# A change to a kernel

A Trainium2 kernel in raw Bass. Each change is traced through the code before it is run; then its result is given, and at the end why.

## The inputs

From the reference program:

~~~python
kernel_name = 'mk_seq_preln_d1_jaxref_r8_dc0886'
_drawn_inputs = setup_inputs
def setup_inputs(seed: int=0):
    np.random.seed(seed)
    _w = jnp.asarray
    def _L0_attn_setup():
        import jax, jax.numpy as jnp
        import numpy as np
        B, L, D = (2, 256, 128)
        H, HD = (16, 64)
        LD = 32
        key = jax.random.key(seed)
        ks = jax.random.split(key, 6)
        s = lambda fan_in: 1.0 / np.sqrt(fan_in)
        x_bld = jax.random.normal(ks[0], (B, L, D), dtype=jnp.float32)
        Wq = jax.random.normal(ks[1], (D, H, HD), dtype=jnp.float32) * s(D)
        Wkv_down = jax.random.normal(ks[2], (D, LD), dtype=jnp.float32) * s(D)
        Wk_up = jax.random.normal(ks[3], (LD, H, HD), dtype=jnp.float32) * s(LD)
        Wv_up = jax.random.normal(ks[4], (LD, H, HD), dtype=jnp.float32) * s(LD)
        Wout = jax.random.normal(ks[5], (H, HD, D), dtype=jnp.float32) * s(H * HD)
        return {'x_bld': x_bld, 'Wq': Wq, 'Wkv_down': Wkv_down, 'Wk_up': Wk_up, 'Wv_up': Wv_up, 'Wout': Wout}
    _L0_attn_in = _L0_attn_setup()
    def _L0_ffn_setup():
        import jax, jax.numpy as jnp
        import numpy as np
        TEMPERATURE = 0.5
        CAPACITY_FACTOR = 1.25
        TOP_K = 1
        key = jax.random.key(seed)
        ks = jax.random.split(key, 5)
        B, S, D, H, E = (4, 256, 128, 256, 8)
        s = 0.02
        return {'x': jax.random.normal(ks[0], (B, S, D), jnp.float32), 'gate_w': jax.random.normal(ks[1], (E, D), jnp.float32) * s, 'gate_b': jnp.zeros((E,), jnp.float32), 'rms_w': jnp.ones((E,), jnp.float32), 'w1': jax.random.normal(ks[2], (E, D, H), jnp.float32) * s, 'b1': jnp.zeros((E, H), jnp.float32), 'w2': jax.random.normal(ks[3], (E, H, D), jnp.float32) * s, 'b2': jnp.zeros((E, D), jnp.float32)}
    _L0_ffn_in = _L0_ffn_setup()
    _d = {'L0_attn_x_bld': _L0_attn_in['x_bld'], 'L0_attn_Wq': _L0_attn_in['Wq'], 'L0_attn_Wkv_down': _L0_attn_in['Wkv_down'], 'L0_attn_Wk_up': _L0_attn_in['Wk_up'], 'L0_attn_Wv_up': _L0_attn_in['Wv_up'], 'L0_attn_Wout': _L0_attn_in['Wout'], 'L0_ffn_gate_w': _L0_ffn_in['gate_w'], 'L0_ffn_gate_b': _L0_ffn_in['gate_b'], 'L0_ffn_rms_w': _L0_ffn_in['rms_w'], 'L0_ffn_w1': _L0_ffn_in['w1'], 'L0_ffn_b1': _L0_ffn_in['b1'], 'L0_ffn_w2': _L0_ffn_in['w2'], 'L0_ffn_b2': _L0_ffn_in['b2']}
    _x0 = _d['L0_attn_x_bld']
    _d['L0_attn_x_bld'] = jax.random.normal(jax.random.fold_in(jax.random.key(seed), 1), (32, 256, 128), dtype=_x0.dtype)
    del _x0
    return _d
def setup_inputs(seed=0):
    import zlib
    import numpy as np
    out = dict(_drawn_inputs(seed))
    spreads = {'L0_ffn_gate_b': (0.0, 0.1),
     'L0_ffn_rms_w': (1.0, 0.2),
     'L0_ffn_b1': (0.0, 0.1),
     'L0_ffn_b2': (0.0, 0.1)}
    factors = {}
    for name, (base, spread) in spreads.items():
        noise = np.random.default_rng([zlib.crc32(name.encode()), seed]).standard_normal(out[name].shape)
        drawn = base * np.exp(spread * noise) if base else spread * noise
        out[name] = jnp.asarray(drawn.astype(out[name].dtype))
    for name, factor in factors.items():
        out[name] = (out[name] * factor).astype(out[name].dtype)
    return out
~~~

## The kernel

This version passes the check below. Parts that the changes do not touch are left out, as marked.

~~~python
import concourse.bass as bass
from concourse import mybir
from contextlib import ExitStack
def preln_block(nc, x, Wq, Wkv, Wk_up, Wv_up, Wout, gate_w, gate_b, rms_w, w1, b1, w2, b2, out):
    F32, F32R, BF16 = mybir.dt.float32, mybir.dt.float32r, mybir.dt.bfloat16
    ALU, ACT, AX = mybir.AluOpType, mybir.ActivationFunctionType, mybir.AxisListType
    B, L, D = x.shape
    _, H, HD = Wq.shape
    C = Wkv.shape[1]
    E, _, FH = w1.shape
    P = 128
    G = P // C
    NG = H // G
    QT = L // P
    NT = B * QT
    NBUF = 3
    PR = 6
    HC = E * FH // P
# ... lines 19 to 24 stand in the diff
    PG = G * L + G * P
    assert QT == 2 and D == P and B % NBUF == 2
    x_tiles = x.rearrange("b (s p) d -> p (b s) d", p=P)
    out_tiles = out.rearrange("b (s p) d -> p (b s) d", p=P)
    keep = ExitStack()
    with keep:
        def sem(name):
            return keep.enter_context(nc.semaphore(name))
        def sb(name, shape, dt=F32, ctx=keep):
            return ctx.enter_context(nc.sbuf_tensor(name, shape, dt))
        X = sb("X", [P, NT, D])
        stats = sb("stats", [P, NT, 6])
        mv = sb("mv", [P, NT, 2])
        std = sb("std", [P, NT])
        rstd = sb("rstd", [P, NT])
# ... lines 40 to 46 stand in the diff
        with ExitStack() as a:
# ... lines 48 to 54 stand in the diff
            q_lo = sb("q_lo", [P, NG, L], F32R, a)
            nmax = sb("nmax", [P, H, QT], F32, a)
            m_hi = sb("m_hi", [H * QT, P], F32R, a)
            m_lo = sb("m_lo", [H * QT, P], F32R, a)
            O = sb("O", [P, NG, L], F32, a)
            On = sb("On", [P, NG, L], F32, a)
            rden = sb("rden", [P, L], F32, a)
            rdb = sb("rdb", [P, NG, L], F32, a)
            wq_sb = Pr[0][:, 0:H * HD]
            wk_sb = Pr[1][0:C, 0:H * HD]
            wv_sb = Pr[2][0:C, 0:H * HD]
            wo_sb = Pr[3][:, 0:H * HD].rearrange("p (g o) -> p g o", o=D)
            wqT = Pr[4][:, 0:H * HD].rearrange("p (g d) -> p g d", d=D)
            wkvT = Pr[5][:, 0:H * C].rearrange("p (v g c) -> p v g c", v=2, c=C)
            wlat = sb("wlat", [P, 3, C], F32, a)
            A = sb("A", [P, H, C], F32, a)
            Wvo = sb("Wvo", [P, NG, D], F32, a)
# ... lines 72 to 83 stand in the diff
            q_stacked = [sem(f"q_stacked{i}") for i in range(NBUF)]
# ... lines 85 to 91 stand in the diff
                for u in range(NBUF):
                    step(u, 0, u, 3)
                with eng.Fori(1, B // NBUF - 1) as r:
                    for u in range(NBUF):
                        step(r * NBUF + u, r, u, 3)
                for i in range(B - 2 - NBUF, B):
                    step(i, i // NBUF, i % NBUF, min(3, B - 1 - i))
            def later(b, k):
                return not isinstance(b, int) or b >= k
            def turn(r, u, k):
                return r + (u + k) // NBUF, (u + k) % NBUF
            with nc.Block() as block:
                @block.sync
                def _(sp):
# ... lines 106 to 108 left out
                    sp.dma_start(X[:, 0:16, :], x_tiles[:, 0:16, :]).then_inc(x_in[0], 16)
                    sp.dma_start(wo_sb, Wout.rearrange("(g a) k o -> (a k) g o", a=2)).then_inc(wo_in, 16)
                    for n in range(1, 4):
                        sp.dma_start(X[:, 16 * n:16 * n + 16, :], x_tiles[:, 16 * n:16 * n + 16, :]).then_inc(x_in[n], 16)
                    sp.dma_start(w1_raw[:, :, :], w1.rearrange("e d f -> d e f")).then_inc(ffn_in, 16)
                    sp.dma_start(w2_sb[:, :, :], w2.rearrange("e (a p) d -> p (e a) d", p=P)).then_inc(ffn_in, 16)
                    def stack_q(b, r, u):
                        sp.wait_ge(q_lo_done, 2 * b + 2)
                        for j in range(G):
                            for k, src in enumerate((q_hi, q_lo, q_hi)):
                                sp.dma_start(Qs[u][k * C:(k + 1) * C, j::G, :].bitcast(F32),
                                             src[j * C:(j + 1) * C, :, :].bitcast(F32)).then_inc(q_stacked[u], 16)
# ... lines 121 to 131 left out
                        if ahead:
                            stack_m(i + 1, *turn(r, u, 1))
                    batches(sp, step)
                    sp.wait_ge(ffn_in, 32)
                @block.gpsimd
                def _(pool):
# ... lines 138 to 147 stand in the diff
                    pool.affine_select(out=one_t[:, :, :], in_=one_t[:, :, :], compare_op=ALU.is_ge, fill=0.0, base=0,
                                       pattern=[[-W, NG], [1, C]], channel_multiplier=0).then_inc(masks_set, 1)
                    pool.wait_ge(masks_set, 1)
                    pool.affine_select(out=one_t[:, :, :], in_=one_t[:, :, :], compare_op=ALU.is_ge, fill=0.0, base=W - 1,
# ... lines 152 to 167 stand in the diff
                        if later(b, 1):
                            pool.wait_ge(out_ready, b)
# ... lines 170 to 175 stand in the diff
                    batches(pool, step)
                    divide(B - 1)
                @block.scalar
                def _(act):
                    act.dma_start(wlat[:, 0, :], Wkv).then_inc(lat_in, 16)
                    act.dma_start(wlat[:, 1, :], Wkv).then_inc(lat_in, 16)
                    act.dma_start(wlat[:, 2, :], Wkv).then_inc(lat_in, 16)
                    act.wait_ge(wT_ready, 1)
                    act.activation(wqT, SB_[:, 0:2, :].rearrange("p a (g d) -> p (a g) d", d=D), ACT.Copy).then_inc(wT_copied, 1)
                    act.activation(wkvT, SB_[:, 2, :].rearrange("p (v g c) -> p v g c", v=2, c=C), ACT.Copy).then_inc(wT_copied, 1)
                    act.wait_ge(Awvo_ready, 1)
                    for s in range(2):
                        act.activation(A[:, :, :].rearrange("p (g a) c -> p g a c", a=2)[:, :, s, :],
                                       SA[:, s, 0:H // 2 * C].rearrange("p (g c) -> p g c", c=C),
                                       ACT.Copy, scale=float(HD) ** -0.5)
                    for j in range(G):
# ... lines 192 to 200 stand in the diff
                    def high_latents(b, u):
                        act.wait_ge(lat_ready, b + 1)
                        act.activation(Ls[u][0:KS, :], banks[0][0:KS, 0:L], ACT.Copy)
                        act.activation(Ln[u][:, :, :].rearrange("p s c -> p (s c)"), banks[0][:, L:L + QT * C],
                                       ACT.Copy).then_inc(lat_hi_done, 1)
                    def high_queries(b, before):
                        if before is not None:
                            act.wait_ge(q_stacked[before[1]], 16 * 3 * G * (before[0] + 1))
# ... lines 209 to 212 left out
                    def copy_o(b, t):
                        act.wait_ge(o_ready, NG * b + t + 1)
                        if later(b, 1):
                            act.wait_ge(on_done, b)
                        act.activation(O[:, t, :], banks[int(t != 1)][:, 0:L], ACT.Copy).then_inc(o_copied, 1)
                    def exps(b, t, u):
                        act.wait_ge(scoresT_ready, NG * b + t + 1)
                        if t >= 2 and later(b, 1):
# ... lines 221 to 227 stand in the diff
                    copy_xT(1)
                    high_latents(1, 1)
                    high_queries(1, (0, 0))
                    def step(i, r, u, ahead):
                        if ahead >= 2:
                            copy_xT(i + 2)
                        exps(i, 0, u)
                        if ahead >= 2:
                            high_latents(i + 2, (u + 2) % NBUF)
# ... lines 237 to 242 left out
                        exps(i, 3, u)
                        copy_o(i, 2)
                        copy_o(i, 3)
                    batches(act, step)
                @block.vector
                def _(dve):
# ... lines 249 to 265 stand in the diff
                        for s in range(QT):
                            n = bass.ds(b * QT + s, 1)
                            ins = dve.tensor_scalar(xn[:, s, :], X[:, n, :].rearrange("p o d -> p (o d)"),
                                                    mv[:, n, 0:1].rearrange("p o d -> p (o d)"), rstd[:, n],
                                                    ALU.subtract, ALU.mult)
                        ins.then_inc(xn_ready, 1)
                    def low_latents(b, u):
                        dve.wait_ge(lat_hi_done, b + 1)
                        dve.tensor_tensor(Ls[u][2 * C:KS, :], banks[0][2 * C:KS, 0:L], Ls[u][2 * C:KS, :].bitcast(F32),
# ... lines 275 to 281 left out
                    def maxima(b, t):
                        dve.wait_ge(scores_ready, NG * b + t + 1)
                        if t == 0 and later(b, 1):
                            dve.wait_ge(mT_ready, b)
                        dve.tensor_reduce(nmax[:, G * t:G * t + G, 0], SA[:, 0, :].rearrange("p (j k) -> p j k", k=P),
                                          axis=AX.X, op=ALU.max, negate=True)
                        dve.tensor_reduce(nmax[:, G * t:G * t + G, 1], SA[:, 1:3, :].rearrange("p a (j k) -> p (a j) k", k=L),
                                          axis=AX.X, op=ALU.max, negate=True).then_inc(max_done, 1)
                    def split_max(b, r, u):
                        dve.wait_ge(mT_ready, b + 1)
                        if later(b, 1):
# ... lines 293 to 297 left out
                    def invert_sums(b):
                        dve.wait_ge(d_ready, b + 1)
                        if later(b, 1):
                            dve.wait_ge(rdb_done, b)
                        dve.reciprocal(rden[:, :], banks[0][:, 0:L]).then_inc(rden_done, 1)
                    def spread_sums(b):
                        dve.wait_ge(rden_done, b + 1)
                        if later(b, 1):
                            dve.wait_ge(on_done, b)
                        dve.sem_inc(shuffles_begun, 1)
                        for t in range(NG):
                            ins = dve.stream_shuffle(rdb[:, t, :], rden[:, :], [C // NG * t] * 32)
                        ins.then_inc(rdb_done, 1)
                    def residual(b):
# ... lines 312 to 317 stand in the diff
                    for b in range(2):
                        low_latents(b, b)
                        low_queries(b)
                    normalize(2)
                    for t in range(NG):
                        maxima(0, t)
                    split_max(0, 0, 0)
                    def step(i, r, u, ahead):
                        if later(i, 1):
                            invert_sums(i - 1)
                        for t in range(NG):
                            if ahead:
                                maxima(i + 1, t)
                            if t == 0 and later(i, 1):
                                spread_sums(i - 1)
                            if t == 0 and ahead >= 2:
                                low_latents(i + 2, (u + 2) % NBUF)
                            if t == 1 and ahead >= 2:
                                low_queries(i + 2)
                        if later(i, 1):
# ... lines 338 to 343 stand in the diff
                    invert_sums(B - 1)
                    spread_sums(B - 1)
                    residual(B - 1)
                @block.tensor
                def _(pe):
                    pe.wait_ge(consts, 1)
                    pe.wait_ge(wq_in, 16)
                    for g in range(H // 2):
                        pe.transpose(SB_[:, g // 4, g % 4 * D:g % 4 * D + D], wq_sb[:, g * P:g * P + P], ident[:, :])
                    pe.wait_ge(wk_in, 32)
                    for v, w in enumerate((wk_sb, wv_sb)):
                        for g in range(H // 2):
                            at = (v * H // 2 + g) * C
                            ins = pe.transpose(SB_[:, 2, at:at + C], w[:, g * P:g * P + P], ident[0:C, 0:C])
# ... lines 358 to 360 left out
                    for h in range(H):
                        g, s = h // 2, h % 2
                        rows = slice(HD * s, HD * s + HD)
                        pe.matmul(SA[:, s, g * C:g * C + C], wqT[rows, g, :], wkvT[rows, 0, g, :], start=True, stop=True)
                    for h in range(H):
                        g, s, t, j = h // 2, h % 2, h // G, h % G
                        rows = slice(HD * s, HD * s + HD)
                        ins = pe.matmul(banks[s][C * j:C * j + C, t * D:t * D + D], wkvT[rows, 1, g, :], wo_sb[rows, g, :],
# ... lines 369 to 379 left out
                    def latents(b):
                        pe.wait_ge(xT_copied, b + 1)
                        pe.matmul(banks[0][0:KS, 0:L], wlat[:, :, :].rearrange("p k c -> p (k c)"), xnT[:, :], start=True, stop=True)
                        for s in range(QT):
                            ins = pe.matmul(banks[0][:, L + s * C:L + s * C + C], xnT[:, s * P:s * P + P], wlat[:, 0, :],
                                            start=True, stop=True)
                        ins.then_inc(lat_ready, 1)
                    def queries(b, k):
                        for t in range(2 * k, 2 * k + 2):
                            ins = pe.matmul(banks[1 - k][:, t % 2 * L:t % 2 * L + L],
                                            A[:, G * t:G * t + G, :].rearrange("p h c -> p (h c)"), xnT[:, :], start=True, stop=True)
                        ins.then_inc(q_ready, 1)
                    def scores(b, t, u):
                        pe.matmul(SA[:, 0, :], ident_b[:, :], mask[:, :, :].rearrange("p j k -> p (j k)"), start=True, stop=False,
                                  skip_group_check=True)
                        for a_ in range(2):
                            pe.matmul(SA[:, 1 + a_, :].rearrange("p (j k) -> p j k", k=L)[:, :, P:L], ident_b[:, :],
                                      mask[:, 0:2, :], start=True, stop=False, skip_group_check=True)
                        for j in range(G):
                            h = G * t + j
                            pe.matmul(SA[:, 0, j * P:j * P + P], Qs[u][0:KS, h, 0:P], Ls[u][0:KS, 0:P],
                                      start=False, stop=True, skip_group_check=True)
                            ins = pe.matmul(SA[:, 1 + j // 2, j % 2 * L:j % 2 * L + L], Qs[u][0:KS, h, P:L], Ls[u][0:KS, :],
                                            start=False, stop=True, skip_group_check=True)
                        ins.then_inc(scores_ready, 1)
                    def scores_T(b, t, u):
                        K = KS + 2
                        for a_ in range(2):
                            h = G * t + 2 * a_
                            pe.matmul(SB_[:, a_, :], Ls[u][0:K, 0:P], Qs[u][0:K, h:h + 2, :].rearrange("p h q -> p (h q)"),
                                      start=True, stop=True)
                        pe.matmul(SB_[:, 2, :], Ls[u][0:K, P:L], Qs[u][0:K, G * t:G * t + G, P:L],
                                  start=True, stop=True).then_inc(scoresT_ready, 1)
                    def parts(u, t):
                        p = Pr[(4 * u + t) % PR]
                        for j in range(G):
                            yield 0, j, p[:, j * L:j * L + L], slice(0, L)
                        for j in range(G):
                            yield 1, j, p[:, G * L + j * P:G * L + j * P + P], slice(P, L)
                    def weigh(b, t, u, bank):
                        pe.wait_ge(masked, NG * b + t + 1)
                        for s, j, p, q in parts(u, t):
                            ins = pe.matmul(bank[C * j:C * j + C, q], Ln[u][:, s, :], p, start=(s == 0), stop=(s == 1),
                                            skip_group_check=True)
# ... lines 424 to 433 stand in the diff
                        for s in range(QT):
                            for t in range(NG):
                                ins = pe.matmul(bank[:, s * D:s * D + D], On[:, t, s * P:s * P + P], Wvo[:, t, :],
                                                start=(t == 0), stop=(t == NG - 1))
                        ins.then_inc(out_ready, 1)
                    def transpose_max():
# ... lines 440 to 449 left out
                    pe.wait_ge(q_stacked[0], 16 * 3 * G)
                    for t in range(NG):
# ... lines 452 to 454 left out
                    pe.wait_ge(max_done, NG)
                    pe.wait_ge(q_lo_done, 4)
                    transpose_max()
                    def step(i, r, u, ahead):
                        r1, u1 = turn(r, u, 1)
                        for t in range(NG):
                            if ahead:
                                if t == 0:
                                    pe.wait_ge(q_stacked[u1], 16 * 3 * G * (r1 + 1))
                                pe.wait_ge(max_done, NG * (i + 1) + t)
                                scores(i + 1, t, u1)
                            if t == 0:
                                if later(i, 1):
# ... lines 468 to 471 left out
                            if t > 0 or later(i, 1):
                                pe.wait_ge(exp_done, NG * i + t)
# ... lines 474 to 476 left out
                            if t == 1 and ahead >= 2:
                                if later(i, 1):
                                    pe.wait_ge(o_copied, NG * i)
# ... lines 480 to 484 left out
                            if t == 2:
                                if ahead >= 2:
                                    pe.wait_ge(q_lo_done, 2 * i + 5)
                                else:
                                    pe.wait_ge(o_copied, NG * i)
# ... lines 490 to 493 left out
                            if t == 3:
                                pe.wait_ge(o_copied, NG * i + 1)
                                weigh(i, 2, u, banks[1])
                                pe.wait_ge(o_copied, NG * i + 2)
                                if later(i, 1):
                                    project(i - 1, banks[0])
                        pe.wait_ge(o_copied, NG * i + 3)
                        if ahead:
                            pe.wait_ge(max_done, NG * (i + 2))
                            transpose_max()
                        if later(i, 1):
# ... lines 505 to 512 left out
        with ExitStack() as f:
# ... lines 514 to 518 left out
            gw = sb("gw", [E, D], F32, f)
# ... lines 520 to 522 left out
            b2_rows = sb("b2_rows", [E, D], F32, f)
            ones = sb("ones", [E, P], F32, f)
            gate_bc = sb("gate_bc", [P, 2, E], F32, f)
            b2_bc = sb("b2_bc", [P, D], F32, f)
            mv2 = [sb(f"mv2_{u}", [P, CT, 2], F32, f) for u in range(2)]
            var_eps = sb("var_eps", [P, CT], F32, f)
            rstd2 = [sb(f"rstd2_{u}", [P, CT], F32, f) for u in range(2)]
            half = sb("half", [P, CT], F32, f)
            euler = sb("euler", [P, CT * E], F32, f)
            xn2 = sb("xn2", [P, CT, D], F32, f)
# ... lines 533 to 535 left out
            lg = sb("lg", [P, CT, E], F32, f)
            lg2 = sb("lg2", [P, CT, E], F32, f)
            ms = sb("ms", [P, CT], F32, f)
            rms = sb("rms", [P, CT], F32, f)
            z = sb("z", [P, CT, E], F32, f)
            ez = sb("ez", [P, CT, E], F32, f)
            zmax = sb("zmax", [P, CT], F32, f)
            g = sb("g", [P, CT], F32, f)
            norm = [sb(f"norm{u}", [P, CT], F32, f) for u in range(2)]
            y = [sb(f"y{u}", [P, CT, D], F32, f) for u in range(2)]
            bank_xT, bank_lg = SB_[:, 0, :], SB_[:, 1, :]
            b1_in, b1_done, gw_in, b2_in, f_consts = sem("b1_in"), sem("b1_done"), sem("gw_in"), sem("b2_in"), sem("f_consts")
            gwT_ready, w1h_done, w_done, gwh_done, bc_ready, bc_done = [sem(n_) for n_ in
                ("gwT_ready", "w1h_done", "w_done", "gwh_done", "bc_ready", "bc_done")]
            st2 = sb("st2", [P, CT, 6], F32, f)
            st2_done, aggrs_begun = sem("st2_done"), sem("aggrs_begun")
            fv = sem("fv")
            var_done, rstd2_done, xn2_done, xT2_ready, xhi_done, xlo_done = [sem(n_) for n_ in
# ... lines 554 to 561 stand in the diff
                    step(c, 0, c, True)
                with eng.Fori(1, NC // 2 - 1) as r:
                    for u in range(2):
                        step(2 * r + u, r, u, True)
                for c in range(NC - 2, NC):
                    step(c, c // 2, c % 2, c + 1 < NC)
            def after(c, k):
                return not isinstance(c, int) or c >= k
            with nc.Block() as block:
                @block.sync
                def _(sp):
# ... lines 573 to 577 left out
                    def step(c, r, u, more):
                        sp.wait_ge(y_done, c + 1)
                        sp.dma_start(out_tiles[:, bass.ds(c * CT, CT), :], y[u][:, :, :]).then_inc(stored[u], 16)
# ... lines 581 to 584 left out
                def _(pool):
# ... lines 586 to 589 left out
                    def rsqrt_var(c, u):
                        pool.wait_ge(var_done, c + 1)
                        pool.tensor_tensor(rstd2[u][:, :], var_eps[:, :], half[:, :], ALU.pow).then_inc(rstd2_done, 1)
                    def gates(c):
                        pool.wait_ge(ms_done, c + 1)
                        pool.tensor_tensor(rms[:, :], ms[:, :], half[:, :], ALU.pow).then_inc(rms_done, 1)
                        pool.wait_ge(z_done, c + 1)
                        pool.tensor_tensor(ez[:, :, :].rearrange("p j e -> p (j e)"), euler[:, :],
                                           z[:, :, :].rearrange("p j e -> p (j e)"), ALU.pow).then_inc(ez_done, 1)
                    rsqrt_var(0, 0)
                    gates(0)
                    def step(c, r, u, more):
                        if more:
# ... lines 603 to 606 left out
                def _(act):
                    act.activation(w1_hi[:, :, :], w1_raw[:, :, :], ACT.Copy).then_inc(w1h_done, 1)
                    def high_x(c, u):
                        act.wait_ge(xT2_ready, c + 1)
                        act.activation(x_hi[u][:, :], bank_xT, ACT.Copy).then_inc(xhi_done, 1)
                    high_x(0, 0)
                    act.wait_ge(gwT_ready, 1)
                    act.activation(b1_col[:, :], SB_[:, 1, E * CT:E * CT + HC], ACT.Copy).then_inc(b1_done, 1)
# ... lines 615 to 621 stand in the diff
                                act.wait_ge(down_done, HC * c + k + 1 - NH)
                            act.activation(hid[k % NH][:, :], SA[:, k % RU, :], ACT.Gelu,
                                           bias=b1_col[:, k:k + 1]).then_inc(hid_done, 1)
                    chunks(act, step)
                @block.vector
                def _(dve):
                    steps = [0]
                    def normalize(c, u):
                        for k in range(CT):
                            n = bass.ds(c * CT + k, 1)
                            ins = dve.bn_stats(st2[:, k, :], X[:, n, :].rearrange("p o d -> p (o d)"))
# ... lines 633 to 635 left out
                        for k in range(CT):
                            ins = dve.bn_aggr(mv2[u][:, k, :], st2[:, k, :])
                        ins.then_inc(fv, 1)
                        dve.wait_ge(fv, 6 * c + 1)
                        dve.tensor_scalar(var_eps[:, :], mv2[u][:, :, 1], EPS, None, ALU.add).then_inc(var_done, 1)
# ... lines 641 to 643 left out
                        for k in range(CT):
                            n = bass.ds(c * CT + k, 1)
                            ins = dve.tensor_scalar(xn2[:, k, :], X[:, n, :].rearrange("p o d -> p (o d)"), mv2[u][:, k, 0:1],
# ... lines 647 to 651 left out
                    def gate_in(c):
                        dve.wait_ge(lg_ready, c + 1)
                        dve.tensor_tensor(lg[:, :, :], bank_lg[:, 0:CT * E].rearrange("p (j e) -> p j e", e=E),
                                          gate_bc[:, 0:1, :].to_broadcast([P, CT, E]), ALU.add).then_inc(fv, 1)
                        dve.wait_ge(fv, 6 * c + 2)
                        dve.tensor_tensor(lg2[:, :, :], lg[:, :, :], lg[:, :, :], ALU.mult).then_inc(fv, 1)
                        dve.wait_ge(fv, 6 * c + 3)
                        dve.tensor_reduce(g[:, :], lg2[:, :, :], axis=AX.X, op=ALU.add).then_inc(fv, 1)
                        dve.wait_ge(fv, 6 * c + 4)
                        dve.tensor_scalar(ms[:, :], g[:, :], 1.0 / E, 1.1920928955078125e-07, ALU.mult, ALU.add).then_inc(ms_done, 1)
                    def gate_out(c, u):
                        dve.wait_ge(rms_done, c + 1)
                        dve.tensor_tensor(lg2[:, :, :], lg[:, :, :], rms[:, :].unsqueeze(2).to_broadcast([P, CT, E]), ALU.mult).then_inc(fv, 1)
# ... lines 665 to 691 stand in the diff
                                                           X[:, n, :].rearrange("p o d -> p (o d)"), ALU.mult, ALU.add)
                        ins.then_inc(y_done, 1)
                    normalize(0, 0)
                    dve.wait_ge(w1h_done, 1)
                    dve.tensor_tensor(w1_lo[:, :, :], w1_raw[:, :, :], w1_hi[:, :, :].bitcast(F32), ALU.subtract)
                    dve.wait_ge(gwT_ready, 1)
                    dve.tensor_copy(gw_hi[:, :], SB_[:, 2, 0:E]).then_inc(gwh_done, 1)
                    dve.wait_ge(gwh_done, 1)
                    dve.tensor_tensor(gw_lo[:, :], SB_[:, 2, 0:E], gw_hi[:, :].bitcast(F32), ALU.subtract)
                    dve.tensor_copy(gate_bc[:, 0, :], SB_[:, 2, E:2 * E])
                    dve.tensor_scalar(gate_bc[:, 1, :], SB_[:, 2, 2 * E:3 * E], 2.0, None, ALU.mult)
                    dve.tensor_copy(b2_bc[:, :], SB_[:, 2, D:2 * D]).then_inc(w_done, 1)
                    low_x(0, 0)
                    dve.wait_ge(w_done, 1)
                    gate_in(0)
                    gate_out(0, 0)
                    def step(c, r, u, more):
                        if more:
# ... lines 710 to 718 stand in the diff
                    pe.wait_ge(gw_in, 48)
                    pe.wait_ge(b2_in, 16)
                    pe.wait_ge(f_consts, 1)
                    pe.wait_ge(b1_in, 16)
                    pe.transpose(SB_[:, 1, E * CT:E * CT + HC], b1_rows[:, :], ident[0:HC, 0:HC])
                    pe.transpose(SB_[:, 2, 0:E], gw[:, :], ident[0:E, 0:E])
                    pe.matmul(SB_[:, 2, E:3 * E], ones[0:1, :], rows[:, :, :].rearrange("o a e -> o (a e)"), start=True, stop=True)
                    pe.matmul(SB_[:, 2, D:2 * D], ones[:, :], b2_rows[:, :], start=True, stop=True).then_inc(gwT_ready, 1)
                    def transpose_x(c):
# ... lines 728 to 730 left out
                        for k in range(CT):
                            ins = pe.transpose(bank_xT[:, k * P:k * P + P], xn2[:, k, :], ident[:, :])
                        ins.then_inc(xT2_ready, 1)
                    def logits(c, u):
# ... lines 735 to 737 left out
                        for k in range(CT):
# ... lines 739 to 742 left out
                    def up(c, k, u):
                        if k >= RU or after(c, 1):
                            pe.wait_ge(hid_done, HC * c + k + 1 - RU)
# ... lines 746 to 748 left out
                        ins.then_inc(up_ready, 1)
                    def down(c, k, u):
                        pe.wait_ge(hid_done, HC * c + k + 1)
                        for j in range(CT):
                            ins = pe.matmul(banks[u][:, j * D:j * D + D], hid[k % NH][:, j * P:j * P + P], w2_sb[:, k, :],
                                            start=(k == 0 and j == 0), stop=(k == HC - 1), skip_group_check=True)
                        ins.then_inc(down_done, 1)
                    transpose_x(0)
                    pe.wait_ge(w_done, 1)
                    pe.wait_ge(b1_done, 1)
                    logits(0, 0)
                    def step(c, r, u, more):
                        up(c, 0, u)
                        if after(c, 2):
                            pe.wait_ge(y_done, c - 1)
# ... lines 764 to 772 stand in the diff
_INS = ["L0_attn_x_bld", "L0_attn_Wq", "L0_attn_Wkv_down", "L0_attn_Wk_up", "L0_attn_Wv_up", "L0_attn_Wout", "L0_ffn_gate_w",
        "L0_ffn_gate_b", "L0_ffn_rms_w", "L0_ffn_w1", "L0_ffn_b1", "L0_ffn_w2", "L0_ffn_b2"]
def kernel(**inputs):
    import numpy as _np
    import concourse.bacc as _bacc
    from concourse import mybir as _mybir
# ... lines 779 to 790 left out
~~~

## The check

Each version is built for the chip and then run in the instruction-level simulator with its race detector on. The run must end, and the outputs must be finite and agree with the reference within bounds. A version can fail by a data race, a semaphore race, a deadlock, NaN or inf, wrong values, a read of memory that it has not written, or a refusal by the build. The simulator fills memory that was never written with NaN and refuses most reads of bytes that still belong to an earlier tile.

## Change 1, to the kernel above

~~~diff
--- before.py
+++ after.py
@@ -19,6 +19,7 @@
     CH = 512
     CT = CH // P
     NC = NT // CT
+    SQ = NT // 4
     EPS = 1e-5
     MASKED = -1.0e30
     KS = 3 * C
@@ -40,7 +41,6 @@
         ident = sb("ident", [P, P])
         w1_raw = sb("w1_raw", [P, E, FH])
         w2_sb = sb("w2_sb", [P, HC, D])
-        eps_col = sb("eps_col", [P, 1])
         banks = [keep.enter_context(nc.psum_tensor(f"bank{i}", [P, 512], F32)) for i in range(2)]
         SA = keep.enter_context(nc.psum_tensor("scores_q", [P, 3, 512], F32))
         SB_ = keep.enter_context(nc.psum_tensor("scores_k", [P, 3, 512], F32))
@@ -48,7 +48,7 @@
             Qs = [sb(f"Qstack{i}", [P, H, L], F32R, a) for i in range(NBUF)]
             Ls = [sb(f"Lstack{i}", [P, L], F32R, a) for i in range(NBUF)]
             Ln = [sb(f"latent{i}", [P, QT, C], F32, a) for i in range(NBUF)]
-            Pr = [sb(f"probs{i}", [P, PG], F32, a) for i in range(PR)]
+            Pr = [sb(f"probs{i}", [P, PG + G * P], F32, a) for i in range(PR)]
             xn = sb("xn", [P, QT, D], F32, a)
             xnT = sb("xnT", [P, L], F32, a)
             q_hi = sb("q_hi", [P, NG, L], F32R, a)
@@ -72,12 +72,14 @@
             ident_b = sb("ident_b", [P, P], BF16, a)
             mask = sb("mask", [P, G, P], BF16, a)
             one_t = sb("one_t", [P, NG, C], F32, a)
+            neg_half = sb("neg_half", [P, SQ], F32, a)
             x_in = [sem(f"x_in{i}") for i in range(4)]
             wq_in, wk_in, wo_in, lat_in, ffn_in = sem("wq_in"), sem("wk_in"), sem("wo_in"), sem("lat_in"), sem("ffn_in")
             consts, zeroed = sem("consts"), sem("zeroed")
             masks_set, ones_set, selects_begun, shuffles_begun = sem("masks_set"), sem("ones_set"), sem("selects_begun"), sem("shuffles_begun")
             wT_ready, wT_copied, Awvo_ready, Awvo_copied = sem("wT_ready"), sem("wT_copied"), sem("Awvo_ready"), sem("Awvo_copied")
-            stats_step, std_done, rstd_done = sem("stats_step"), sem("std_done"), sem("rstd_done")
+            var_ready, rstd_done = sem("var_ready"), sem("rstd_done")
+            stats_done, aggr_done = sem("stats_done"), sem("aggr_done")
             xn_ready, xT_ready, xT_copied = sem("xn_ready"), sem("xT_ready"), sem("xT_copied")
             lat_ready, lat_hi_done, lat_lo_done = sem("lat_ready"), sem("lat_hi_done"), sem("lat_lo_done")
             q_ready, q_hi_done, q_lo_done = sem("q_ready"), sem("q_hi_done"), sem("q_lo_done")
@@ -85,7 +87,7 @@
             m_stacked = [sem(f"m_stacked{i}") for i in range(NBUF)]
             scores_ready, max_done = sem("scores_ready"), sem("max_done")
             mT_ready, mhi_done, m_done = sem("mT_ready"), sem("mhi_done"), sem("m_done")
-            scoresT_ready, exp_done, masked = sem("scoresT_ready"), sem("exp_done"), sem("masked")
+            scoresT_ready, exp_done, masked, summed = sem("scoresT_ready"), sem("exp_done"), sem("masked"), sem("summed")
             o_ready, o_copied, d_ready, rden_done, rdb_done = sem("o_ready"), sem("o_copied"), sem("d_ready"), sem("rden_done"), sem("rdb_done")
             on_done, out_ready, x1_done, stats2_done = sem("on_done"), sem("out_ready"), sem("x1_done"), sem("stats2_done")
             def batches(eng, step):
@@ -138,10 +140,14 @@
                     pool.memset(ident[:, :], 0.0).then_inc(zeroed, 1)
                     pool.memset(mask[:, :, :], 0.0).then_inc(zeroed, 1)
                     pool.memset(one_t[:, :, :], 1.0).then_inc(zeroed, 1)
-                    pool.memset(eps_col[:, :], EPS).then_inc(zeroed, 1)
+                    pool.memset(neg_half[:, :], -0.5).then_inc(zeroed, 1)
                     pool.wait_ge(zeroed, 4)
                     pool.affine_select(out=ident[:, :], in_=ident[:, :], compare_op=ALU.not_equal, fill=1.0, base=0,
                                        pattern=[[-1, P]], channel_multiplier=1).then_inc(consts, 1)
+                    def root(n):
+                        pool.wait_ge(var_ready, n + 1)
+                        pool.tensor_tensor(rstd[:, SQ * n:SQ * n + SQ], std[:, SQ * n:SQ * n + SQ], neg_half[:, :],
+                                           ALU.pow).then_inc(rstd_done, 1)
                     pool.affine_select(out=mask[:, :, :], in_=mask[:, :, :], compare_op=ALU.is_ge, fill=MASKED, base=0,
                                        pattern=[[0, G], [-1, P]], channel_multiplier=1).then_inc(consts, 1)
                     W = C // NG
@@ -152,16 +158,19 @@
                                        pattern=[[W, NG], [-1, C]], channel_multiplier=0).then_inc(consts, 1)
                     pool.wait_ge(consts, 3)
                     pool.tensor_copy(ident_b[:, :], ident[:, :]).then_inc(consts, 1)
+                    root(0)
                     def mask_probs(b, t, r, u):
                         g = (4 * u + t) % PR
                         pool.wait_ge(exp_done, NG * b + t + 1)
                         pool.sem_inc(selects_begun, 1)
-                        low = Pr[g][:, 0:G * L].rearrange("p (j q) -> p j q", q=L)[:, :, 0:P]
-                        high = Pr[g][:, G * L:PG].rearrange("p (j q) -> p j q", q=P)
+                        blocks = Pr[g][:, :].rearrange("p (n q) -> p n q", q=P)
+                        low, high, late = blocks[:, 0:2 * G:2, :], blocks[:, 2 * G:3 * G, :], blocks[:, 1:2 * G:2, :]
                         for part in (low, high):
                             ins = pool.affine_select(out=part, in_=part, compare_op=ALU.is_ge, fill=0.0, base=0,
                                                      pattern=[[0, G], [1, P]], channel_multiplier=-1)
                         ins.then_inc(masked, 1)
+                        pool.wait_ge(masked, NG * b + t + 1)
+                        pool.tensor_tensor(blocks[:, 3 * G:4 * G, :], late, high, ALU.add).then_inc(summed, 1)
                     def divide(b):
                         pool.wait_ge(o_copied, NG * b + NG)
                         pool.wait_ge(rdb_done, b + 1)
@@ -170,6 +179,8 @@
                         pool.tensor_tensor(On[:, :, :], O[:, :, :], rdb[:, :, :], ALU.mult).then_inc(on_done, 1)
                     def step(i, r, u, ahead):
                         for t in range(NG):
+                            if t == 2 and isinstance(i, int) and i + 1 < 4:
+                                root(i + 1)
                             mask_probs(i, t, r, u)
                             if t == 1 and later(i, 1):
                                 divide(i - 1)
@@ -192,9 +203,6 @@
                         ins = act.activation(Wvo[C * j:C * j + C, :, :],
                                              (banks[j % 2])[C * j:C * j + C, :].rearrange("p (t o) -> p t o", o=D), ACT.Copy)
                     ins.then_inc(Awvo_copied, 1)
-                    act.wait_ge(stats_step, 1)
-                    act.wait_ge(zeroed, 4)
-                    act.activation(std[:, :], mv[:, :, 1], ACT.Sqrt, bias=eps_col[:, 0:1]).then_inc(std_done, 1)
                     def copy_xT(b):
                         act.wait_ge(xT_ready, b + 1)
                         act.activation(xnT[:, :], banks[0][:, 0:L], ACT.Copy).then_inc(xT_copied, 1)
@@ -221,7 +229,7 @@
                             act.wait_ge(d_ready, b)
                         if t < 2 and later(b, 2):
                             act.wait_ge(d_ready, b - 1)
-                        act.activation(Pr[(NG * u + t) % PR][:, :], SB_[:, :, :].rearrange("p a q -> p (a q)"), ACT.Exp).then_inc(exp_done, 1)
+                        act.activation(Pr[(NG * u + t) % PR][:, 0:PG], SB_[:, :, :].rearrange("p a q -> p (a q)"), ACT.Exp).then_inc(exp_done, 1)
                     copy_xT(0)
                     high_latents(0, 0)
                     high_queries(0, None)
@@ -249,17 +257,18 @@
                     for u in range(NBUF):
                         ins = dve.memset(Ls[u][KS:P, :].bitcast(F32), 1.0)
                     ins.then_inc(ones_set, 1)
-                    for n in range(NT):
-                        if n % 16 == 0:
-                            dve.wait_ge(x_in[n // 16], 16)
-                        ins = dve.bn_stats(stats[:, n, :], X[:, n, :])
-                    ins.then_inc(stats2_done, 1)
-                    dve.wait_ge(stats2_done, 1)
-                    for n in range(NT):
-                        ins = dve.bn_aggr(mv[:, n, :], stats[:, n, :])
-                    ins.then_inc(stats_step, 1)
-                    dve.wait_ge(std_done, 1)
-                    dve.reciprocal(rstd[:, :], std[:, :]).then_inc(rstd_done, 1)
+                    def token_stats(n):
+                        dve.wait_ge(x_in[n], 16)
+                        for k in range(SQ * n, SQ * n + SQ):
+                            ins = dve.bn_stats(stats[:, k, :], X[:, k, :])
+                        ins.then_inc(stats_done, 1)
+                        dve.wait_ge(stats_done, n + 1)
+                        for k in range(SQ * n, SQ * n + SQ):
+                            ins = dve.bn_aggr(mv[:, k, :], stats[:, k, :])
+                        ins.then_inc(aggr_done, 1)
+                        dve.wait_ge(aggr_done, n + 1)
+                        dve.tensor_scalar(std[:, SQ * n:SQ * n + SQ], mv[:, SQ * n:SQ * n + SQ, 1], EPS, None,
+                                          ALU.add).then_inc(var_ready, 1)
                     def normalize(b):
                         if later(b, 1):
                             dve.wait_ge(xT_ready, b)
@@ -312,6 +321,7 @@
                         dve.wait_ge(out_ready, b + 1)
                         xb = X[:, bass.ds(b * QT, QT), :]
                         dve.tensor_tensor(xb, banks[0][:, 0:L].rearrange("p (s d) -> p s d", d=D), xb, ALU.add).then_inc(x1_done, 1)
+                    token_stats(0)
                     dve.wait_ge(rstd_done, 1)
                     normalize(0)
                     normalize(1)
@@ -338,6 +348,9 @@
                             residual(i - 1)
                         if ahead:
                             split_max(i + 1, *turn(r, u, 1))
+                        if isinstance(i, int) and i + 1 < 4:
+                            token_stats(i + 1)
+                            dve.wait_ge(rstd_done, i + 2)
                         if ahead >= 3:
                             normalize(i + 3)
                     batches(dve, step)
@@ -424,10 +437,12 @@
                         ins.then_inc(o_ready, 1)
                     def sums(b, u, bank):
                         for t in range(NG):
-                            pe.wait_ge(masked, NG * b + t + 1)
-                            for s, j, p, q in parts(u, t):
-                                ins = pe.matmul(bank[C * j:C * j + C, q], one_t[:, t, :], p, start=(s == 0 and t == 0),
-                                                stop=(s == 1 and t == NG - 1), skip_group_check=True)
+                            pe.wait_ge(summed, NG * b + t + 1)
+                            blocks = Pr[(NG * u + t) % PR][:, :].rearrange("p (n q) -> p n q", q=P)
+                            for j in range(G):
+                                last = 3 * G + j
+                                ins = pe.matmul(bank[C * j:C * j + C, 0:L], one_t[:, t, :], blocks[:, 2 * j:last + 1:last - 2 * j, :],
+                                                start=(t == 0), stop=(t == NG - 1), skip_group_check=True)
                         ins.then_inc(d_ready, 1)
                     def project(b, bank):
                         pe.wait_ge(on_done, b + 1)
@@ -554,8 +569,8 @@
                 ("var_done", "rstd2_done", "xn2_done", "xT2_ready", "xhi_done", "xlo_done")]
             lg_ready, ms_done, rms_done, z_done, ez_done, norm_done = [sem(n_) for n_ in
                 ("lg_ready", "ms_done", "rms_done", "z_done", "ez_done", "norm_done")]
-            up_ready, hid_done, down_done, yb_done, y_done = [sem(n_) for n_ in
-                ("up_ready", "hid_done", "down_done", "yb_done", "y_done")]
+            up_ready, hid_done, down_done, gate_step, bias_added, y_done = [sem(n_) for n_ in
+                ("up_ready", "hid_done", "down_done", "gate_step", "bias_added", "y_done")]
             stored = [sem(f"stored{u}") for u in range(2)]
             def chunks(eng, step):
                 for c in range(2):
@@ -615,7 +630,7 @@
                     act.wait_ge(b1_done, 1)
                     def step(c, r, u, more):
                         for k in range(HC):
-                            if more and k == 8:
+                            if more and k == 5:
                                 high_x(c + 1, 1 - u)
                             act.wait_ge(up_ready, HC * c + k + 1)
                             if k >= NH or after(c, 1):
@@ -665,27 +680,27 @@
                         dve.wait_ge(fv, 6 * c + 5)
                         dve.tensor_tensor(lg[:, :, :], lg2[:, :, :], gate_bc[:, 1:2, :].to_broadcast([P, CT, E]), ALU.mult).then_inc(fv, 1)
                         dve.wait_ge(fv, 6 * c + 6)
-                        dve.tensor_reduce(zmax[:, :], lg[:, :, :], axis=AX.X, op=ALU.max).then_inc(yb_done, 1)
-                        dve.wait_ge(yb_done, 8 * c + 1)
+                        dve.tensor_reduce(zmax[:, :], lg[:, :, :], axis=AX.X, op=ALU.max).then_inc(gate_step, 1)
+                        dve.wait_ge(gate_step, 5 * c + 1)
                         dve.tensor_tensor(z[:, :, :], lg[:, :, :], zmax[:, :].unsqueeze(2).to_broadcast([P, CT, E]), ALU.subtract).then_inc(z_done, 1)
                         dve.wait_ge(ez_done, c + 1)
-                        dve.tensor_reduce(ms[:, :], ez[:, :, :], axis=AX.X, op=ALU.add).then_inc(yb_done, 1)
-                        dve.wait_ge(yb_done, 8 * c + 2)
-                        dve.reciprocal(g[:, :], ms[:, :]).then_inc(yb_done, 1)
-                        dve.wait_ge(yb_done, 8 * c + 3)
-                        dve.tensor_scalar(zmax[:, :], g[:, :], 1e-06, None, ALU.add).then_inc(yb_done, 1)
-                        dve.wait_ge(yb_done, 8 * c + 4)
-                        dve.reciprocal(ms[:, :], zmax[:, :]).then_inc(yb_done, 1)
-                        dve.wait_ge(yb_done, 8 * c + 5)
+                        dve.tensor_reduce(ms[:, :], ez[:, :, :], axis=AX.X, op=ALU.add).then_inc(gate_step, 1)
+                        dve.wait_ge(gate_step, 5 * c + 2)
+                        dve.reciprocal(g[:, :], ms[:, :]).then_inc(gate_step, 1)
+                        dve.wait_ge(gate_step, 5 * c + 3)
+                        dve.tensor_scalar(zmax[:, :], g[:, :], 1e-06, None, ALU.add).then_inc(gate_step, 1)
+                        dve.wait_ge(gate_step, 5 * c + 4)
+                        dve.reciprocal(ms[:, :], zmax[:, :]).then_inc(gate_step, 1)
+                        dve.wait_ge(gate_step, 5 * c + 5)
                         dve.tensor_tensor(norm[u][:, :], g[:, :], ms[:, :], ALU.mult).then_inc(norm_done, 1)
                     def finish(c, r, u):
                         dve.wait_ge(down_done, HC * c + HC)
                         if after(c, 2):
                             dve.wait_ge(stored[u], 16 * r)
                         dve.tensor_tensor(y[u][:, :, :], banks[u][:, :].rearrange("p (j d) -> p j d", d=D),
-                                          b2_bc[:, :].unsqueeze(1).to_broadcast([P, CT, D]), ALU.add).then_inc(yb_done, 3)
+                                          b2_bc[:, :].unsqueeze(1).to_broadcast([P, CT, D]), ALU.add).then_inc(bias_added, 1)
                         dve.wait_ge(norm_done, c + 1)
-                        dve.wait_ge(yb_done, 8 * c + 8)
+                        dve.wait_ge(bias_added, c + 1)
                         for k in range(CT):
                             n = bass.ds(c * CT + k, 1)
                             ins = dve.scalar_tensor_tensor(y[u][:, k, :], y[u][:, k, :], norm[u][:, k:k + 1],
@@ -710,9 +725,8 @@
                             normalize(c + 1, 1 - u)
                             low_x(c + 1, 1 - u)
                             gate_in(c + 1)
+                            gate_out(c + 1, 1 - u)
                         finish(c, r, u)
-                        if more:
-                            gate_out(c + 1, 1 - u)
                     chunks(dve, step)
                 @block.tensor
                 def _(pe):
@@ -764,9 +778,9 @@
                         for k in range(1, HC):
                             up(c, k, u)
                             down(c, k - 1, u)
-                            if more and k == 6:
+                            if more and k == 4:
                                 transpose_x(c + 1)
-                            if more and k == 11:
+                            if more and k == 7:
                                 logits(c + 1, 1 - u)
                         down(c, HC - 1, u)
                     chunks(pe, step)
~~~

### Trace

1. Hunks in order.
   - `SQ = NT // 4`.
   - `eps_col` is removed.
   - `Pr` grows from `PG` to `PG + G * P` columns.
   - `neg_half` [P, SQ] is added.
   - `var_ready`, `stats_done`, `aggr_done` and `summed` replace `stats_step` and `std_done`.
   - Pool: the fourth memset now fills `neg_half`; `root(n)` is new. `mask_probs` gains a wait and an add, and `root(i + 1)` is placed at `t == 2`.
   - ACT: the Sqrt is removed, and `exps` writes columns 0:PG.
   - DVE: `token_stats(n)` works by quarters, called once up front and then at the end of steps 0 to 2.
   - PE: `sums` reads block pairs.
   - FFN: `yb_done` splits into `gate_step` and `bias_added`; `gate_out` moves before `finish`; `high_x` moves to k 5, `transpose_x` to k 4, `logits` to k 7.

2. Shapes: B=32, L=256, C=32, G=NG=4, QT=2, NT=64, SQ=16, PG=1536. Each `Pr` is 2048 columns, 8192 bytes, so growth is 12 KiB over six. The outer tensors come to about 51 KiB and the attention ones to about 130 KiB. The sum of about 181 KiB is below the 208 KiB the Trainium skill's SBUF page calls usable. Space is no issue.

3. Block view: 2048/128 = 16 blocks. `low` is blocks 0,2,4,6; `late` is 1,3,5,7; `high` is 8 to 11; the sum goes to 12 to 15. In `sums`, j=0 slices 0:13:12, giving 0 and 12; j=3 slices 6:16:9, giving 6 and 15. Block 2j serves queries 0:128 and block 12+j serves queries 128:256, the latter holding late+high. This equals the old two-part sum. `start=(t == 0)` per j uses a different 32-partition quadrant each, so no group clears another's bits.

4. Is the add ordered after both selects? `pool.wait_ge(masked, NG * b + t + 1)` precedes it, and the inc sits on the second select. `late` comes from the exp, waited for by `exp_done`. Blocks 12 to 15 are read only after `summed`. The `Pr` reuse is gated by `d_ready` in `exps`, and `d_ready` follows `sums`, which waited on `summed`. This closes.

5. Quarter 0: DVE waits `x_in[0]`, runs 16 bn_stats, waits `stats_done` 1, aggregates, waits `aggr_done` 1, then adds EPS and increments `var_ready` to 1. Pool's `root(0)` waits 1 and raises to -0.5, with `neg_half` written under `zeroed` 4. `rstd_done` becomes 1. `normalize(0)` to `normalize(2)` need columns 0 to 5, inside quarter 0. `normalize(8)` is called at step 5, after quarter 1. The values are right.

6. Now the placement of the later quarters. Can Pool's `root(1)` block work that DVE needs before it reaches `token_stats(1)`? The queues in step 0 (`ahead` = 3, `later(0, 1)` false):
   - Pool: `mask_probs(0,0)`, `mask_probs(0,1)`, then at t=2 `root(1)`: `pool.wait_ge(var_ready, n + 1)`, value 2. Only afterwards comes `mask_probs(0,2)`, which raises `masked` to 3.
   - DVE: `maxima(1,0)` to `maxima(1,3)`, `low_latents(2)`, `low_queries(2)`, then `split_max(1, ...)`, and only then `token_stats(1)`, which raises `var_ready` to 2.
   - PE: `scores(1,0)` to `scores(1,3)` interleaved with the rest; at t=3 `weigh(i, 2, u, banks[1])`; then `pe.wait_ge(o_copied, NG * i + 3)`, then `transpose_max()`.

7. DVE side: `maxima(1,3)` needs `scores_ready` 8, issued by PE at t=3 ahead of `weigh(0,2)`, so DVE gets past it. Then `split_max(1)` begins with `dve.wait_ge(mT_ready, b + 1)`, value 2. The body of `transpose_max` is left out, but the waits `mT_ready, b + 1` and `mT_ready, b` fix one increment per call. The call before the loop gives 1; the second is at the end of PE's step 0.

8. PE side: `weigh(0,2)` begins with `pe.wait_ge(masked, NG * b + t + 1)`, value 3. `masked` stands at 2, since only `mask_probs(0,0)` and `(0,1)` have run. So `transpose_max` is not issued, because PE's queue is in program order past that wait.

9. Does something else raise `var_ready` to 2 or `masked` to 3? `var_ready` is incremented only in `token_stats`, whose first call gave 1. `masked` is incremented only on the last select of each `mask_probs`. The circle is closed: Pool at `var_ready` 2 waits for DVE; DVE at `mT_ready` 2 waits for PE; PE at `masked` 3 waits for Pool. `exp_done` and x loads cannot break it. It does not depend on timing.

10. FFN, briefly. `gate_step` gets increments at zmax, ms, g, zmax, ms: five per chunk, matching `5 * c + 1` to `5 * c + 5`. `bias_added` gets one per chunk. `gate_out(c + 1, 1 - u)` writes `norm[1 - u]` while `finish(c)` reads `norm[u]`. ACT at k=5 has finished gelu 0 to 4, and PE's `transpose_x` at k=4 needs at most gelu 0 to 3 through `down(c, 3)`, so this part adds no cycle. The waits inside `transpose_x` are left out.

11. Removed names: `eps_col`, `std_done` and `stats_step` lose their users in the same diff, and no printed wait on them remains. Pool `pow` with fp32 SBUF operands matches the form in `rsqrt_var`. No build refusal appears.

12. Weighing: the arithmetic and the block pairs hold and nothing earlier in the run looks unordered. The three-engine cycle in attention step 0 is met on every schedule, before any output is stored. The forecast is a hang in step 0, with Pool in `root(1)`, DVE in `split_max(1)` and PE in `weigh(0,2)`.

Verdict before the run: it deadlocks (chance of passing: 3 in 100).

### Result

The version deadlocked.

~~~text
DeadlockException: Deadlock detected!
simulate(): machine quiescent with 45 timeline(s) still parked — deadlock:
  core 0 I-105: parked on SemWait { wait: SyncWait { sync_type: semaphore, id: 142, ant_name: Some("m_done"), wait_mode: sem_ge_imm, wait_value: Some(2), wait_reg: None }, receive_overhead_ns: 0 }
  core 0 I-1201: parked on SemWait { wait: SyncWait { sync_type: semaphore, id: 140, ant_name: Some("mT_ready"), wait_mode: sem_ge_imm, wait_value: Some(2), wait_reg: None }, receive_overhead_ns: 11 }
  core 0 I-2120: parked on SemWait { wait: SyncWait { sync_type: semaphore, id: 145, ant_name: Some("masked"), wait_mode: sem_ge_imm, wait_value: Some(3), wait_reg: None }, receive_overhead_ns: 29 }
  core 0 I-299: parked on SemWait { wait: SyncWait { sync_type: semaphore, id: 119, ant_name: Some("var_ready"), wait_mode: sem_ge_imm, wait_value: Some(2), wait_reg: None }, receive_overhead_ns: 35 }
[cut]
~~~

## Trying a fix

Step 9 found it: I-299 is Pool's `root(1)` at `var_ready` 2, I-1201 `split_max(1)` at `mT_ready` 2, I-2120 `weigh(0,2)` at `masked` 3; the message is cut. `token_stats(i + 1)` belongs first in DVE's step, ahead of every wait there, so Pool's order can stay.

~~~diff
--- before.py
+++ after.py
@@ -334,4 +334,6 @@
                     split_max(0, 0, 0)
                     def step(i, r, u, ahead):
+                        if isinstance(i, int) and i + 1 < 4:
+                            token_stats(i + 1)
                         if later(i, 1):
                             invert_sums(i - 1)
@@ -350,5 +352,4 @@
                             split_max(i + 1, *turn(r, u, 1))
                         if isinstance(i, int) and i + 1 < 4:
-                            token_stats(i + 1)
                             dve.wait_ge(rstd_done, i + 2)
                         if ahead >= 3:
~~~

In step 0 the statistics now wait only for `x_in[1]` and DVE's own counts, so `var_ready` reaches 2 and Pool goes on to `masked` 3. In steps 1 and 2, DVE's preceding step needs nothing from Pool past `root(i + 1)`. Counts and space stay unchanged; `residual` writes only early columns of quarter 0. The remaining risk is a fault in block sums or the FFN that the deadlock hid, or in left-out lines. Chance of passing: 88 in 100.

The patched version passed the check.

The pass confirms the ring as the cause; the patched version was not run on a chip. The patch cures it: `var_ready` no longer depends on Pool's later masks. It gives up having `maxima` queued ahead of later quarters' statistics. By the printed waits, a place ahead of `residual(i - 1)` would also do; that was not run, and it rests on left-out lines of PE's step. The forecast's "`residual` writes only early columns of quarter 0" holds for the calls that come before `token_stats(3)`, which is all that the patch needs; over the whole run `residual` covers every batch. The FFN hunks passed, though none was tested alone.

## Why change 1 failed

The deciding rule comes from the code: each queue runs in program order, so a ring of waits holds on every schedule. Before the change all statistics were finished up front, so no printed Pool wait inside a step depended on DVE work queued behind that step's `split_max`. A chip would hang too (not run): the Trainium skill's page on debugging hangs names an unsatisfiable set of semaphore waits as a cause.

The trace in hindsight. The forecast was right, by the real cause. Steps 6 to 9 decided it, and they hold. Recounted: about 51 KiB outer and 130 KiB attention space, and blocks 0 and 12, 6 and 15 in `sums`.

Step 7 inferred one `mT_ready` increment per `transpose_max` call from its waits, since the body is left out; the parked wait agrees. Step 10 leaves the waits in `transpose_x` open, and the first run stopped before the FFN. The patched version's pass settles that such lines hold in the simulator.

To carry over. When per-step work is split between two in-order queues, place the consumer's wait against everything the producer must pass first: here Pool waited for DVE's statistics ahead of a mask that PE, and through PE the DVE, needed before DVE could reach those statistics.
